# A change to a kernel

A Trainium2 kernel in raw Bass. Each change is traced through the code before it is run; then its result is given, and at the end why.

## The inputs

From the reference program:

~~~python
kernel_name = 'mk_decoder_postln_d1_seqx_r4_95dfd9'
~~~

The reference program's inputs, by name, type and shape:

~~~text
x: float32 [16, 256, 512]
ctx_2048: float32 [16, 256, 512]
L0_attn_Wq: float32 [512, 512]
L0_attn_Wk: float32 [512, 512]
L0_attn_Wv: float32 [512, 512]
L0_attn_Wo: float32 [512, 512]
L0_attn_bo: float32 [512]
L0_attn_lq1: float32 [16]
L0_attn_lq2: float32 [16]
L0_attn_lk1: float32 [16]
L0_attn_lk2: float32 [16]
L0_xattn_decay: float32 [1, 16, 1]
L0_ffn_W_fc: float32 [2048, 512]
L0_ffn_W_proj: float32 [512, 2048]
~~~

## The kernel

This version passes the check below. Parts that the changes do not touch are left out, as marked.

~~~python
from contextlib import ExitStack
import concourse.bass as bass
from concourse import mybir
import numpy as np
F32 = mybir.dt.float32
F32R = mybir.dt.float32r
BF16 = mybir.dt.bfloat16
I32 = mybir.dt.int32
ALU = mybir.AluOpType
ACT = mybir.ActivationFunctionType
AX = mybir.AxisListType.X
P = 128
B, S, D = 16, 256, 512
T = B * S
SB = 512
NSB = T // SB
TT = SB // P
KC = D // P
H = 16
HD = D // H
QD = HD // 2
LANES = P // H
G = SB // LANES
HID = 2048
HC = HID // P
WGROUP = 64
FMAX = float(np.finfo(np.float32).max)
# ... lines 28 to 30 left out
QSCALE = float(QD) ** -0.5
SCAN_SCALE = 2.0 ** -20
SCAN_CLAMP = 2.0 ** 59
SCAN_VAR_MAX = FMAX / D * SCAN_SCALE ** 2
RSQRT_MAGIC = 1597463007.0
# ... lines 36 to 41 stand in the diff
    if m >= 2:
        return [ap]
# ... lines 44 to 48 left out
def program(nc, x_in, ctx_in, wq, wk, wv, wo, bo, lq1, lq2, lk1, lk2, decay, w_fc, w_proj, out):
    x_t = x_in.rearrange("b s d -> (b s) d").rearrange("(i t p) d -> i p t d", i=NSB, p=P)
    ctx_t = ctx_in.rearrange("b s d -> (b s) d").rearrange("(i t p) d -> i p t d", i=NSB, p=P)
# ... lines 52 to 61 stand in the diff
    w2_scr = nc.dram_tensor("w2_scr", [P, HC, D], F32, kind="Internal").ap()
    with ExitStack() as stack:
# ... lines 64 to 71 stand in the diff
                spot[r] = region[r]
        def sb(r, name, shape, dt):
            size = int(np.prod(shape[1:])) * (2 if dt == BF16 else 4)
            where = spot[r]
            spot[r] += (size + 31) // 32 * 32
            return nc.alloc_sbuf_tensor_at(name, shape, dt, offset=where)
# ... lines 78 to 87 left out
        o_ms = sb("s", "o_ms", [P, G], F32)
        o_rs = sb("s", "o_rs", [P, G], F32)
        nt1 = sb("s", "nt1", [P, G], F32)
        nt2 = sb("s", "nt2", [P, G], F32)
        gsum = sb("s", "gsum", [P, 2 * D // WGROUP], F32)
# ... lines 93 to 103 left out
        wl = sb("x", "wl", [P, 3, KC, D], F32R)
        xth = sb("x", "xth", [P, KC, SB], F32R)
        xtl = sb("x", "xtl", [P, KC, SB], F32R)
        xa = sb("x", "xa", [P, TT, D], F32)
        f_sb = sb("x", "f_sb", [P, 3, SB], F32)
# ... lines 109 to 124 stand in the diff
        w_raw = sb("y", "w_raw", [P, 4, KC, D], F32)
        wo_st = sb("z", "wo_st", [P, 2, KC, D], F32R)
        restart()
        woh = sb("x", "woh", [P, KC, D], F32R)
        wol = sb("x", "wol", [P, KC, D], F32R)
# ... lines 130 to 149 left out
        ps_f = stack.enter_context(nc.psum_tensor("ps_f", [P, 2, 512], F32))
        ps_s = stack.enter_context(nc.psum_tensor("ps_s", [P, 4, 512], F32))
        ps_o = stack.enter_context(nc.psum_tensor("ps_o", [P, 512], F32))
        ps_t = stack.enter_context(nc.psum_tensor("ps_t", [P, 512], F32))
# ... lines 154 to 158 left out
        zeroed = sem("zeroed")
# ... lines 160 to 163 left out
        f_ps, f_ev = sem("f_ps"), sem("f_ev")
# ... lines 165 to 173 stand in the diff
        av_cp, av_sq = sem("av_cp"), sem("av_sq")
# ... lines 175 to 184 stand in the diff
        wo_ld, bo_ld, dec_ld, w1_ld = (sem(n) for n in ("wo_ld", "bo_ld", "dec_ld", "w1_ld"))
# ... lines 186 to 212 left out
        O_STEPS = 2 + RSQRT_STEPS
# ... lines 214 to 218 left out
        def rsqrt(step, y, x, t1, t2):
            step(nc.vector.tensor_scalar(y.bitcast(I32), x.bitcast(I32), -0.5, RSQRT_MAGIC, ALU.mult, ALU.add))
            for _ in range(3):
# ... lines 222 to 236 stand in the diff
            if isinstance(i, int) and i == 1:
                return ps_f[:, t % 2, :]
            return ps_o[:] if later(i) else (ps_f[:, 0, :], ps_f[:, 1, :], ps_o[:])[t % 3]
        def x2_bank(i, t):
            return ps_t[:] if t % 2 == 0 else ps_o[:] if later(i) else ps_f[:, 1, :]
# ... lines 242 to 257 left out
        def _(sp):
# ... lines 259 to 268 left out
            for part in range(2):
                sp.wait_ge(wtr_hi, 16)
                sp.wait_ge(wtr_lo, 16)
                sp.dma_start(wo_scr[part], wo_st[:, part, :, :].bitcast(F32)).then_inc(wo_wr, 16)
            def hold(*waits):
                for n, (signal, value) in enumerate(waits):
                    if n and not isinstance(value, int):
                        sp.sem_inc(passed, 1)
                    sp.wait_ge(signal, value)
            def f_written(i, chunks):
# ... lines 279 to 293 stand in the diff
                q_load(i, 0)
# ... lines 295 to 309 stand in the diff
            def w2_write(i):
                for r in range(2):
                    hold((wt_ev, at(i, 4, r + 3)))
                    sp.dma_start(w2_scr[:, bass.ds(i * 2 + r, 1), :],
                                 w_st[:, r:r + 1, :]).then_inc(wt_wr[r], 16)
            def body(i, do_2, do_1, do_o, last=False):
                if do_2:
                    v2_load(i - 2)
                if not later(i):
                    sp.dma_start(w_in[:].rearrange("p (r d) -> p r d", d=D), fc_t[i]).then_inc(wt_ld, 16)
                if not last:
                    hold((xt_ps, at(i, 4, 4)))
                    sp.dma_start(xa[:], x_t[i + 1]).then_inc(xa_ld, 16)
                if do_1:
                    first_half_load(i - 1)
                if later(i):
                    hold((wt_ps, at(i, 4, 0)))
                    sp.dma_start(w_in[:].rearrange("p (r d) -> p r d", d=D), fc_t[i]).then_inc(wt_ld, 16)
                    w2_write(i - 1)
# ... lines 329 to 335 stand in the diff
                hold((wt_ps, at(i, 4, 2)))
                sp.dma_start(w_in[:].rearrange("p (b n) -> p b n", b=4), proj_t[i]).then_inc(wt_ld, 16)
                for r in range(2):
                    hold((wt_ev, at(i, 4, r + 1)))
                    sp.dma_start(w1_scr[:, :, bass.ds(i * 256 + r * P, P)],
# ... lines 341 to 350 left out
            def load_first(i):
                sp.dma_start(cx[:], ctx_t[i]).then_inc(cx_ld, 16)
# ... lines 353 to 355 left out
            sp.dma_start(woh[:].bitcast(F32), wo_scr[0]).then_inc(wo_ld, 16)
            sp.dma_start(wol[:].bitcast(F32), wo_scr[1]).then_inc(wo_ld, 16)
            w2_write(NSB - 1)
            hold(*f_written(NSB - 1, (9, 10, 11)), *((w, at(NSB, 32, 0)) for w in wt_wr))
            sp.dma_start(bob[:], bo.rearrange("(a n) -> a n", a=1).to_broadcast([P, D])).then_inc(bo_ld, 16)
            sp.dma_start(xb[:], x_t[0]).then_inc(xb_ld, 16)
# ... lines 362 to 375 stand in the diff
            for half in (slice(0, 2), slice(2, 4)):
                sp.dma_start(w1[:, half, :].bitcast(F32), w1_scr[:, half, :]).then_inc(w1_ld, 16)
                if half.start == 0:
                    o_write(NSB - 2)
            hold((av_ps, at(NSB, 4, 0)))
            for half in (slice(0, HC // 2), slice(HC // 2, HC)):
                sp.dma_start(w2[:, half, :].bitcast(F32), w2_scr[:, half, :]).then_inc(w2_ld[half.start > 0], 16)
            o_write(NSB - 1)
            def body_b(i, prep, fin):
                if fin:
                    hold((o2_done, at(i, TT, 0)))
                    sp.dma_start(out_t[i - 1], res[:]).then_inc(out_wr, 16)
                if prep:
# ... lines 389 to 391 left out
                    sp.dma_start(xb[:], x_t[i + 2]).then_inc(xb_ld, 16)
# ... lines 393 to 402 left out
        def _(pe):
            pe.wait_ge(id_set, 2)
            for n in range(16):
# ... lines 406 to 410 left out
                for c in range(KC):
                    last = nc.tensor.transpose(ps_s[:, n % 4, c * P:(c + 1) * P],
# ... lines 413 to 416 left out
            def x_transpose(i, t):
# ... lines 418 to 427 left out
                for k in range(KC):
                    last = nc.tensor.transpose(x_bank(t)[:, k * P:(k + 1) * P], xa[:, t, k * P:(k + 1) * P], ident[:])
                last.then_inc(xt_ps, 1)
            def project(i, n, beside):
# ... lines 432 to 437 left out
                for k in range(KC):
                    for w, xx in ((wh, xth), (wh, xtl), (wl, xth)):
                        last = nc.tensor.matmul(ps_f[:, n % 2, :], w[:, n // 4, k, cols], xx[:, k, :],
                                                start=(k == 0 and xx is xth and w is wh),
                                                stop=(k == KC - 1 and w is wl))
                    if k == KC - 1:
                        last.then_inc(f_ps, 1)
                    beside(k)
            def scores(i, c, first, end):
                if first == 0:
                    if c % 2 == 0:
                        pe.wait_ge(qbd_ld, at(i, 256, 128 * (c // 2 + 1)))
                    if c == 0:
                        pe.wait_ge(k2_ld, at(i, 16, 16))
                    if c >= 2 or later(i):
                        pe.wait_ge(s_y, at(i, 4, c - 1))
# ... lines 454 to 472 stand in the diff
                            pe.wait_ge(s_y, at(NSB, 4, -1))
                        elif not (isinstance(i, int) and i == NSB - 2):
# ... lines 475 to 485 stand in the diff
            def w_transpose(i, u, r):
                pe.wait_ge(wt_ev, at(i, 4, 2 * u + r))
                if r == 0:
                    tiles = TT if u == 0 or isinstance(i, int) and i == NSB - 1 else 2 * TT - 1
                    pe.wait_ge(xt_hi, at(i, TT, tiles))
                    pe.wait_ge(xt_lo, at(i, TT, tiles))
                pe.wait_ge(wt_qs, at(i, 2, u + 1))
                for k in range(4):
# ... lines 494 to 497 left out
                    last = nc.tensor.transpose(ps_t[:, k * P:(k + 1) * P], src, ident[:])
                last.then_inc(wt_ps, 1)
            def woven_scores(i, half, first, end):
                for c in range(2):
                    a, b = max(first - 32 * c, 0), min(end - 32 * c, 32)
                    if a < b:
                        scores(i, 2 * half + c, a, b)
            def woven_mix(i, first, end):
                mix(i, first // 16, first % 16, (end - 1) % 16 + 1)
            def body(i, do_2, do_1, do_o):
                for t in range(TT):
                    x_transpose(i, t)
                    if do_2:
                        woven_scores(i - 2, 1, CUTS_2[t], CUTS_2[t + 1])
# ... lines 512 to 532 left out
            def ctx_transpose(i, t):
# ... lines 534 to 541 left out
                for k in range(KC):
                    last = nc.tensor.transpose(ps_t[:, k * P:(k + 1) * P], cx[:, t, k * P:(k + 1) * P], ident[:])
                last.then_inc(cx_ps, 1)
            def out_project(i, t, beside=None):
                if t == 0:
                    pe.wait_ge(ot_hi, i + 1)
# ... lines 548 to 559 stand in the diff
                    pe.wait_ge(xx_lo, TT)
# ... lines 561 to 564 left out
                rows = slice(t * P, (t + 1) * P)
                for k in range(KC):
                    for a, w in ((oth, woh), (oth, wol), (otl, woh)):
                        last = nc.tensor.matmul(proj_bank(i, t), a[:, k, rows], w[:, k, :],
# ... lines 569 to 574 left out
            def scan_transpose(i, t):
# ... lines 576 to 580 left out
                for k in range(KC):
                    last = nc.tensor.transpose(ps_t[:, k * P:(k + 1) * P], kv[:, k, t * P:(t + 1) * P], ident[:])
                last.then_inc(rs_ps, 1)
            def x2_transpose(i, t):
                bank = x2_bank(i, t)
# ... lines 586 to 635 left out
            def mean_square(i):
# ... lines 637 to 641 left out
                for t in range(TT):
                    last = nc.tensor.matmul(ps_t[:, t:t + 1], h_acc[:, t * P:(t + 1) * P], ones[:],
# ... lines 644 to 663 left out
            mix(NSB - 2, 2, 0, G // 4)
            x2_transpose(0, 0)
            x2_transpose(0, 1)
            scores(NSB - 1, 3, 0, G // 2)
# ... lines 668 to 674 stand in the diff
                out_project(1, t, lambda k: woven_mix(NSB - 1, 32 * (t - 2) + 8 * k, 32 * (t - 2) + 8 * (k + 1)))
# ... lines 676 to 699 left out
        def _(act):
            for n in range(16):
                act.wait_ge(wtr_ps, n + 1)
                m, k = n // 4, n % 4
                for high, raw in zip(weight_columns(m, weight_part(m, k, wh, 0), True),
                                     weight_columns(m, ps_s[:, k, :], False)):
                    last = nc.scalar.activation(high, raw, ACT.Copy, scale=QSCALE if m == 0 else 1.0)
# ... lines 707 to 709 left out
            def x_upper(i, t):
# ... lines 711 to 713 left out
                nc.scalar.activation(xth[:, :, t * P:(t + 1) * P], x_bank(t).rearrange("p (k t) -> p k t", k=KC),
                                     ACT.Copy).then_inc(xt_hi, 1)
            def f_copy(i, n):
# ... lines 717 to 746 stand in the diff
                    act.wait_ge(wt_wr[r], at(i, 32, 16 * u))
                nc.scalar.activation(w_st[:, r, :], ps_t[:], ACT.Copy).then_inc(wt_ev, 1)
            def body(i, do_2, do_1, do_o):
                for t in range(TT):
                    x_upper(i, t)
                if later(i):
# ... lines 753 to 761 stand in the diff
                    if n in W_FIRST:
# ... lines 763 to 770 left out
                        exps(i - 1, 1)
# ... lines 772 to 781 stand in the diff
                    act.wait_ge(op_ps, at(i, TT, 0))
                nc.scalar.activation(oth[:], ot[:], ACT.Copy).then_inc(ot_hi, 1)
            def ctx_square(i, t):
# ... lines 785 to 787 left out
                nc.scalar.activation(kv[:, :, t * P:(t + 1) * P], ps_t[:].rearrange("p (k t) -> p k t", k=KC),
                                     ACT.Square).then_inc(cx_sq, 1)
# ... lines 790 to 861 left out
        def _(v):
            for n in range(16):
# ... lines 864 to 866 left out
                for low, high, raw in zip(weight_columns(m, weight_part(m, k, wl, 1), True),
                                          weight_columns(m, weight_part(m, k, wh, 0), True),
                                          weight_columns(m, ps_s[:, k, :], False)):
                    last = nc.vector.scalar_tensor_tensor(out=low, in0=raw, scalar=QSCALE if m == 0 else 1.0,
# ... lines 871 to 880 left out
            nc.vector.tensor_scalar(lam[:], lam[:], LAM_INIT, None, ALU.add).then_inc(lam_step, 1)
            v.wait_ge(lam_step, 4)
            def x_lower(i, t):
                v.wait_ge(xt_ps, at(i, TT, t + 1))
                v.wait_ge(xt_hi, at(i, TT, t + 1))
                cols = slice(t * P, (t + 1) * P)
                nc.vector.tensor_tensor(xtl[:, :, cols], x_bank(t).rearrange("p (k t) -> p k t", k=KC),
                                        xth[:, :, cols].bitcast(F32), ALU.subtract).then_inc(xt_lo, 1)
# ... lines 889 to 901 stand in the diff
                v.wait_ge(s_cap, at(i, 4, c + 1))
                nc.vector.scalar_tensor_tensor(out=y, in0=y, scalar=FMAX,
                                               in1=mx.unsqueeze(2).to_broadcast([P, G // 2, 2 * H]),
                                               op0=ALU.min, op1=ALU.subtract).then_inc(s_sub, 1)
            def soft_second(i, c):
                s, gh = c // 2, c % 2
                groups = slice(gh * (G // 2), (gh + 1) * (G // 2))
                inv = row_inv[:, c % 2, :]
                v.wait_ge(s_exp, at(i, 4, c + 1))
                nc.vector.tensor_reduce(out=row_sum[:, c % 2, :], in_=sc[:, c % 2, :, :], op=ALU.add,
                                        axis=AX).then_inc(s_sum, 1)
# ... lines 913 to 937 stand in the diff
                def step(ins):
                    n[0] += 1
# ... lines 940 to 958 stand in the diff
                if u == 1:
# ... lines 960 to 993 stand in the diff
                v.wait_ge(ot_hi, i + 1)
                if later(i):
                    v.wait_ge(op_ps, at(i, TT, 0))
                nc.vector.tensor_tensor(otl[:], ot[:], oth[:].bitcast(F32), ALU.subtract).then_inc(ot_lo, 1)
            def add_projection(i, t):
                v.wait_ge(op_ps, at(i, TT, t + 1))
                v.wait_ge(xb_bias, at(i, TT, t + 1))
                nc.vector.tensor_tensor(xb[:, t, :], proj_bank(i, t), xb[:, t, :], ALU.add).then_inc(y_done, 1)
                v.wait_ge(y_done, at(i, TT, t + 1))
                nc.vector.bn_stats(stats[:, t, :], xb[:, t, :]).then_inc(y_st, 1)
            def norm(i, sem_, per, first, ready, src, dst, done, eps=LN_EPS, scale=None, var_max=None, parts=stats):
                n = [first]
                def step(ins):
                    n[0] += 1
                    ins.then_inc(sem_, 1)
                    v.wait_ge(sem_, at(i, per, n[0]))
# ... lines 1010 to 1061 left out
            def hidden_rms(i):
                n = [0]
                def step(ins):
                    n[0] += 1
                    ins.then_inc(m_step, 1)
                    v.wait_ge(m_step, at(i, M_STEPS, n[0]))
# ... lines 1068 to 1071 left out
            def add_hidden(i, t):
# ... lines 1073 to 1075 left out
                nc.vector.scalar_tensor_tensor(out=res[:, t, :], in0=res[:, t, :], scalar=h_rs[:, t:t + 1],
                                               in1=x2c[:, t, :], op0=ALU.mult, op1=ALU.add).then_inc(o1_done, 1)
                v.wait_ge(o1_done, at(i, TT, t + 1))
                nc.vector.bn_stats(o_stats[:, t, :], res[:, t, :]).then_inc(o1_st, 1)
            def out_norm(i):
                norm(i, m2_step, N_STEPS_LN, 0, o1_st, res, res, o2_done, parts=o_stats)
# ... lines 1082 to 1087 stand in the diff
            add_projection(0, 0)
            soft_second(NSB - 2, 2)
# ... lines 1090 to 1095 stand in the diff
            for c in (0, 1):
# ... lines 1097 to 1122 stand in the diff
            def body_b(i, prep, fin):
                for j in range(HC):
# ... lines 1125 to 1156 left out
        def _(pool):
            nc.gpsimd.memset(ident[:], 0.0).then_inc(id_set, 1)
            pool.wait_ge(id_set, 1)
            nc.gpsimd.affine_select(out=ident[:], in_=ident[:], compare_op=ALU.not_equal, fill=1.0, base=0,
                                    pattern=[[-1, P]], channel_multiplier=1).then_inc(id_set, 1)
            nc.gpsimd.memset(ones[:], 1.0).then_inc(const_ok, 1)
            pool.wait_ge(wtr_ps, 16)
# ... lines 1164 to 1188 stand in the diff
                        add_bias(i + 1, j)
                    pool.wait_ge(h_done, at(i, HC, j + 1))
                    src = h_sb[:, j % 4, :]
                    if j == 0:
                        if fin:
                            pool.wait_ge(ms_ps, i)
                        nc.gpsimd.tensor_tensor(h_acc[:], src, src, ALU.mult).then_inc(hq_done, 1)
# ... lines 1196 to 1218 left out
~~~

## The check

Each version is built for the chip and then run in the instruction-level simulator with its race detector on. The run must end, and the outputs must be finite and agree with the reference within bounds. A version can fail by a data race, a semaphore race, a deadlock, NaN or inf, wrong values, a read of memory that it has not written, or a refusal by the build. The simulator fills memory that was never written with NaN and refuses most reads of bytes that still belong to an earlier tile.

## Change 1, to the kernel above

~~~diff
--- before.py
+++ after.py
@@ -36,6 +36,8 @@
 RSQRT_STEPS = 10
 def at(i, per, k):
     return i * per + k
+def lane_slot(t):
+    return (t % 4) * 2 + t // 4
 def later(i):
     return not (isinstance(i, int) and i == 0)
 def weight_columns(m, ap, stored):
@@ -52,10 +54,9 @@
     out_t = out.rearrange("b s d -> (b s) d").rearrange("(i t p) d -> i p t d", i=NSB, p=P)
     fc_t = w_fc.rearrange("(i r p) d -> i p r d", i=NSB, p=P)
     proj_t = w_proj.rearrange("(b p) (i n) -> i p b n", p=P, i=NSB)
-    q_scr = nc.dram_tensor("q_scr", [NSB, LANES, D, G], F32, kind="Internal").ap()
+    q_scr = nc.dram_tensor("q_scr", [NSB, D, SB], F32, kind="Internal").ap()
     k_scr = nc.dram_tensor("k_scr", [NSB, LANES, D, G], F32, kind="Internal").ap()
     v_scr = nc.dram_tensor("v_scr", [NSB, LANES, D, G], F32, kind="Internal").ap()
-    d_scr = nc.dram_tensor("d_scr", [P, H * G], F32, kind="Internal").ap()
     o_scr = nc.dram_tensor("o_scr", [NSB, LANES, D, G], F32, kind="Internal").ap()
     wo_scr = nc.dram_tensor("wo_scr", [2, P, KC, D], F32, kind="Internal").ap()
     w1_scr = nc.dram_tensor("w1_scr", [P, KC, HID], F32, kind="Internal").ap()
@@ -64,8 +65,8 @@
         def sem(name):
             return stack.enter_context(nc.semaphore(name))
         base = (nc.sbuf_base + 31) // 32 * 32
-        region = {"x": base, "y": base + 92 * 1024, "z": base + 124 * 1024,
-                  "c": base + 156 * 1024, "s": base + 202 * 1024}
+        region = {"x": base, "y": base + 90 * 1024, "z": base + 122 * 1024,
+                  "c": base + 154 * 1024, "s": base + 202 * 1024}
         spot = dict(region)
         def restart():
             for r in "xyzc":
@@ -109,16 +110,15 @@
         w_in = sb("x", "w_in", [P, 2 * D], F32)
         w_b = sb("x", "w_b", [P, 2 * D], BF16)
         w_pos = sb("x", "w_pos", [P, 2 * D], BF16)
-        w_neg = sb("x", "w_neg", [P, 2 * D], BF16)
         w_st = sb("x", "w_st", [P, 2, D], F32)
         qbd = sb("y", "qbd", [P, LANES, H, G], F32)
         dbd = sb("z", "dbd", [P, LANES, H, G], F32)
         k2 = sb("c", "k2", [P, 2 * H, G], F32)
         v2 = sb("c", "v2", [P, HD, G], F32)
         sc = sb("c", "sc", [P, 2, G // 2, 2 * H], F32)
-        p1 = sb("c", "p1", [P, H, G], F32)
-        p2 = sb("c", "p2", [P, H, G // 2], F32)
-        diff = sb("c", "diff", [P, H, G], F32)
+        st = sb("c", "st", [P, G // 2, 2 * H], F32)
+        p1 = sb("c", "p1", [P, G, H], F32)
+        dt = sb("c", "dt", [P, H, G], F32)
         o_sb = sb("c", "o_sb", [P, HD, G], F32)
         o_sq = sb("c", "o_sq", [P, 2, SB], F32)
         restart()
@@ -165,9 +165,9 @@
         f_wr = [sem(f"f_wr{n}") for n in range(3)]
         qbd_ld = sem("qbd_ld")
         k2_ld, v2_ld, dbd_ld = sem("k2_ld"), sem("v2_ld"), sem("dbd_ld")
-        d_wr, o_wr = sem("d_wr"), sem("o_wr")
+        d_tr, o_wr = sem("d_tr"), sem("o_wr")
         s_ps = sem("s_ps")
-        s_neg, s_y, s_max, s_cap = sem("s_neg"), sem("s_y"), sem("s_max"), sem("s_cap")
+        s_neg, s_y, s_add, s_max, s_cap = (sem(n) for n in ("s_neg", "s_y", "s_add", "s_max", "s_cap"))
         s_sub, s_exp, s_sum = sem("s_sub"), sem("s_exp"), sem("s_sum")
         s_inv, s_lam, s_p2, s_diff = sem("s_inv"), sem("s_lam"), sem("s_p2"), sem("s_diff")
         av_ps = sem("av_ps")
@@ -175,10 +175,12 @@
         o_red = sem("o_red")
         o_step = sem("o_step")
         o_done = sem("o_done")
+        o_rdy = sem("o_rdy")
         wt_ld = sem("wt_ld")
         wt_b = sem("wt_b")
         wt_step = sem("wt_step")
         wt_pn = sem("wt_pn")
+        wt_sg = sem("wt_sg")
         wt_q, wt_qs = sem("wt_q"), sem("wt_qs")
         wt_ps, wt_ev = sem("wt_ps"), sem("wt_ev")
         wt_wr = [sem(f"wt_wr{n}") for n in range(2)]
@@ -222,15 +224,17 @@
                 step(nc.vector.tensor_tensor(t1, y, y, ALU.mult))
                 step(nc.vector.scalar_tensor_tensor(out=t2, in0=t1, scalar=-0.5, in1=x, op0=ALU.mult, op1=ALU.mult))
                 step(nc.vector.scalar_tensor_tensor(out=y, in0=t2, scalar=1.5, in1=y, op0=ALU.add, op1=ALU.mult))
-        CUTS_2 = [0, 5, 10, 15, 18, 22, 27, 32, 38, 43, 48, 54, 59, 64]
-        CUTS_1 = [0, 0, 0, 7, 13, 20, 26, 33, 39, 46, 52, 58, 64]
-        CUTS_M = [0, 6, 12, 16, 22, 28, 32, 38, 44, 48, 54, 60, 64]
+        CUTS_2 = [0, 0, 32, 32, 32, 32, 32, 32, 32, 32, 32, 32, 32, 64]
+        CUTS_1 = [0, 0, 0, 0, 32, 32, 32, 32, 32, 32, 32, 32, 64]
+        CUTS_M = [0, 0, 0, 0, 16, 16, 32, 32, 32, 32, 48, 48, 64]
         W_FIRST = (7, 8)
         W_SECOND = 1
         def mix_bank(i, c):
             if c % 2 == 0:
                 return ps_f[:, 0, :] if isinstance(i, int) and i == NSB - 2 else ps_s[:, 0, :]
             return ps_o[:]
+        def o_chunk(c):
+            return o_sb[:].rearrange("p e (j g) -> p e j g", j=4)[:, :, :, 4 * c:4 * (c + 1)]
         def x_bank(t):
             return ps_t[:] if t % 2 == 0 else ps_f[:, 0, :]
         def proj_bank(i, t):
@@ -279,15 +283,18 @@
                 return [(f_wr[n % 3], at(i, 64, 16 * (n // 3 + 1))) for n in chunks]
             def q_load(i, s):
                 for t in range(LANES):
-                    sp.dma_start(qbd[H * t:H * (t + 1), t, :, :],
-                                 q_scr[i, t, s * 256:(s + 1) * 256, :].rearrange("(d a) g -> d a g", a=H)
-                                 ).then_inc(qbd_ld, 16)
+                    sp.dma_start(qbd[H * t:H * (t + 1), lane_slot(t), :, :],
+                                 q_scr[i, s * 256:(s + 1) * 256, t * G:(t + 1) * G]
+                                 .rearrange("(d a) g -> d a g", a=H)).then_inc(qbd_ld, 16)
             def k2_load(i):
                 sp.dma_start(k2[:], k_scr[i].rearrange("t (d h) g -> (t d) h g", h=2 * H)).then_inc(k2_ld, 16)
             def v2_load(i):
                 hold(*([(av_ps, at(i, 4, 0))] if later(i) else []),
                      *f_written(i, (9, 10, 11)))
-                sp.dma_start(v2[:], v_scr[i].rearrange("t (h e) g -> (t h) e g", e=HD)).then_inc(v2_ld, 16)
+                for t in range(LANES):
+                    at_t = H * (2 * (t % 4) + t // 4)
+                    sp.dma_start(v2[at_t:at_t + H, :, :],
+                                 v_scr[i, t].rearrange("(h e) g -> h e g", e=HD)).then_inc(v2_ld, 16)
             def first_half_load(i):
                 hold((s_ps, at(i, 4, 0)) if later(i) else (zeroed, 2), *f_written(i, (0, 1, 5, 6, 7)))
                 k2_load(i)
@@ -295,15 +302,11 @@
             def second_half_load(i):
                 hold((s_ps, at(i, 4, 2)), *f_written(i, (2, 3)))
                 q_load(i, 1)
-            def diff_write(i):
-                hold((s_diff, at(i, 2, 2)))
-                sp.dma_start(d_scr, diff[:].rearrange("p h g -> p (h g)")).then_inc(d_wr, 16)
             def dbd_load(i):
-                hold((d_wr, at(i, 16, 16)))
+                hold((d_tr, i + 1))
                 for t in range(LANES):
                     sp.dma_start(dbd[H * t:H * (t + 1), t, :, :],
-                                 d_scr[H * t:H * (t + 1), :].rearrange("a (h g) -> h a g", g=G)
-                                 ).then_inc(dbd_ld, 16)
+                                 dt[H * t:H * (t + 1), :, :]).then_inc(dbd_ld, 16)
             def o_write(i):
                 hold((o_done, i + 1))
                 sp.dma_start(o_scr[i].rearrange("t (a e) g -> (t a) e g", e=HD), o_sb[:]).then_inc(o_wr, 16)
@@ -329,7 +332,6 @@
                 if do_o:
                     o_write(i - 3)
                 if do_2:
-                    diff_write(i - 2)
                     dbd_load(i - 2)
                 if do_1:
                     second_half_load(i - 1)
@@ -362,14 +364,12 @@
             v2_load(NSB - 2)
             o_write(NSB - 3)
             first_half_load(NSB - 1)
-            diff_write(NSB - 2)
             dbd_load(NSB - 2)
             second_half_load(NSB - 1)
             hold((ot_hi, 1), (ot_lo, 1), (op_ps, TT), (cx_ps, TT))
             load_first(1)
             hold((x2_done, TT))
             sp.dma_start(xb[:], x_t[1]).then_inc(xb_ld, 16)
-            diff_write(NSB - 1)
             v2_load(NSB - 1)
             dbd_load(NSB - 1)
             hold((s_ps, at(NSB, 4, 0)))
@@ -454,19 +454,20 @@
                     before = 0 if isinstance(i, int) and i == NSB - 1 else 3
                     if c == 2 and later(i):
                         pe.wait_ge(av_cp, at(i - 1, 4, before))
-                        pe.wait_ge(av_sq, at(i - 1, 4, before))
-                bank = ps_s[:, 2 * (c % 2):2 * (c % 2) + 2, :].rearrange("p b (g h) -> p (b g) h", h=2 * H)
-                for g in range(first, end):
-                    gg = (c % 2) * (G // 2) + g
-                    last = nc.tensor.matmul(bank[:, g, :], qbd[:, :, :, gg].rearrange("p a b -> p (a b)"),
-                                            k2[:, :, gg], start=True, stop=True)
+                for n in range(first, end):
+                    gq, j = n // 4, n % 4
+                    g = j * 16 + (c % 2) * 8 + gq
+                    last = nc.tensor.matmul(ps_s[32 * j:32 * (j + 1), 2 * (c % 2) + gq // 4,
+                                                 (gq % 4) * P:(gq % 4 + 1) * P],
+                                            k2[:, :, g], qbd[:, :, :, g].rearrange("p a b -> p (a b)"),
+                                            start=True, stop=True)
                 if end == G // 2:
                     last.then_inc(s_ps, 1)
             def mix(i, c, first, end):
                 if first == 0:
                     if c == 0:
                         pe.wait_ge(dbd_ld, at(i, 128, 128))
-                        pe.wait_ge(v2_ld, at(i, 16, 16))
+                        pe.wait_ge(v2_ld, at(i, 128, 128))
                         if isinstance(i, int) and i == NSB - 2:
                             pe.wait_ge(y_done, TT)
                         if isinstance(i, int) and i == NSB - 1:
@@ -475,11 +476,12 @@
                             pe.wait_ge(s_y, at(i + 1, 4, 1))
                     if c >= 2 or later(i):
                         pe.wait_ge(av_cp, at(i, 4, c - 1))
-                        pe.wait_ge(av_sq, at(i, 4, c - 1))
-                for g in range(first, end):
-                    gg = c * (G // 4) + g
-                    last = nc.tensor.matmul(mix_bank(i, c)[:, g * HD:(g + 1) * HD],
-                                            dbd[:, :, :, gg].rearrange("p a b -> p (a b)"), v2[:, :, gg],
+                for n in range(first, end):
+                    gq, jj = n // 4, n % 4
+                    b8, b7 = jj // 2, jj % 2
+                    last = nc.tensor.matmul(mix_bank(i, c)[32 * jj:32 * (jj + 1), gq * P:(gq + 1) * P],
+                                            v2[:, :, jj * 16 + 4 * c + gq],
+                                            dbd[:, :, :, (4 * c + gq) * 4 + b7 * 2 + b8].rearrange("p a b -> p (a b)"),
                                             start=True, stop=True)
                 if end == G // 4:
                     last.then_inc(av_ps, 1)
@@ -548,12 +550,10 @@
                     pe.wait_ge(ot_lo, i + 1)
                     if isinstance(i, int) and i == 1:
                         pe.wait_ge(av_cp, at(NSB - 1, 4, -1))
-                        pe.wait_ge(av_sq, at(NSB - 1, 4, -1))
                     if not later(i):
                         pe.wait_ge(wo_ld, 32)
                         pe.wait_ge(f_ev, at(NSB, 12, 0))
                         pe.wait_ge(av_cp, at(NSB - 2, 4, 0))
-                        pe.wait_ge(av_sq, at(NSB - 2, 4, 0))
                 elif isinstance(i, int) and i == 1:
                     pe.wait_ge(y_done, at(i, TT, t - 1))
                     pe.wait_ge(xx_hi, TT)
@@ -668,7 +668,7 @@
             x2_transpose(0, 2)
             x2_transpose(0, 3)
             mix(NSB - 2, 3, 0, G // 4)
-            pe.wait_ge(d_wr, 16 * NSB)
+            pe.wait_ge(d_tr, NSB)
             out_project(1, 0)
             out_project(1, 1)
             for t in (2, 3):
@@ -717,30 +717,37 @@
                 act.wait_ge(f_ps, at(i, 12, n + 1))
                 if n >= 3 or later(i):
                     act.wait_ge(f_wr[n % 3], at(i, 64, 16 * (n // 3)))
-                nc.scalar.activation(f_sb[:, n % 3, :], ps_f[:, n % 2, :], ACT.Copy).then_inc(f_ev, 1)
+                rows = slice((n % 4) * P, (n % 4 + 1) * P)
+                if n < 8:
+                    nc.scalar.activation(f_sb[:, n % 3, :], ps_f[:, n % 2, :], ACT.Copy).then_inc(f_ev, 1)
+                else:
+                    nc.scalar.activation(f_sb[:, n % 3, :].rearrange("p (l m g) -> p l m g", l=LANES, m=4),
+                                         ps_f[:, n % 2, :].rearrange("p (m l g) -> p l m g", l=LANES, m=4),
+                                         ACT.Copy).then_inc(f_ev, 1)
                 act.wait_ge(f_ev, at(i, 12, n + 1))
-                act.dma_start((q_scr, k_scr, v_scr)[n // 4][i, :, (n % 4) * P:(n % 4 + 1) * P, :]
-                              .rearrange("t f g -> f t g"),
-                              f_sb[:, n % 3, :].rearrange("p (t g) -> p t g", g=G)).then_inc(f_wr[n % 3], 16)
+                if n < 4:
+                    act.dma_start(q_scr[i, rows, :], f_sb[:, n % 3, :]).then_inc(f_wr[n % 3], 16)
+                else:
+                    act.dma_start((k_scr, v_scr)[n // 8][i, :, rows, :].rearrange("t f g -> f t g"),
+                                  f_sb[:, n % 3, :].rearrange("p (t g) -> p t g", g=G)).then_inc(f_wr[n % 3], 16)
             def exps(i, c):
                 act.wait_ge(s_sub, at(i, 4, c + 1))
                 nc.scalar.activation(sc[:, c % 2, :, :], sc[:, c % 2, :, :], ACT.Exp).then_inc(s_exp, 1)
             def mixed(i, c):
-                act.wait_ge(av_ps, at(i, 4, c + 1))
-                if c == 0 and later(i):
-                    act.wait_ge(o_wr, at(i, 16, 0))
-                nc.scalar.activation(o_sb[:, :, c * 16:(c + 1) * 16], mix_bank(i, c).rearrange("p (g e) -> p e g", e=HD),
-                                     ACT.Copy).then_inc(av_cp, 1)
+                act.wait_ge(av_cp, at(i, 4, c + 1))
                 if c >= 2:
                     act.wait_ge(o_red, at(i, 4, c - 1))
-                nc.scalar.activation(o_sq[:, c % 2, :], mix_bank(i, c), ACT.Square).then_inc(av_sq, 1)
+                nc.scalar.activation(o_sq[:, c % 2, :].rearrange("p (j g e) -> p j g e", j=4, e=HD),
+                                     o_chunk(c).rearrange("p e j g -> p j g e"), ACT.Square).then_inc(av_sq, 1)
             def w_round(i, u):
                 act.wait_ge(wt_ld, at(i, 32, 16 * (u + 1)))
                 if u == 1:
                     act.wait_ge(wt_pn, at(i, 2, 1))
                 elif later(i):
                     act.wait_ge(wt_pn, at(i, 2, 0))
-                nc.scalar.activation(w_b[:], w_in[:], ACT.Copy).then_inc(wt_b, 1)
+                nc.scalar.activation(w_b[:], w_in[:], ACT.Abs).then_inc(wt_b, 1)
+                act.wait_ge(wt_b, at(i, 2, u + 1))
+                nc.scalar.activation(w_in[:], w_in[:], ACT.Sign).then_inc(wt_sg, 1)
             def w_copy(i, u, r):
                 act.wait_ge(wt_ps, at(i, 4, 2 * u + r + 1))
                 if u == 1 or later(i):
@@ -753,9 +760,10 @@
                     w_copy(i - 1, 1, 0)
                 if do_2:
                     exps(i - 2, 2)
+                if do_o:
+                    mixed(i - 3, 2)
+                    mixed(i - 3, 3)
                 for n in range(12):
-                    if do_2 and n >= 9:
-                        mixed(i - 2, n - 9)
                     f_copy(i, n)
                     if do_2 and n == 2:
                         exps(i - 2, 3)
@@ -772,10 +780,13 @@
                     if n == W_SECOND and later(i):
                         w_copy(i - 1, 1, 1)
                 if do_2:
-                    mixed(i - 2, 3)
+                    mixed(i - 2, 0)
+                    mixed(i - 2, 1)
             phase_a(act, body)
             for r in range(2):
                 w_copy(NSB - 1, 1, r)
+            mixed(NSB - 3, 2)
+            mixed(NSB - 3, 3)
             def out_upper(i):
                 act.wait_ge(ot_ld, at(i, 64, 64))
                 if later(i):
@@ -889,13 +900,16 @@
             def soft_first(i, c):
                 y = sc[:, c % 2, :, :]
                 mx = row_max[:, c % 2, :]
-                bank = ps_s[:, 2 * (c % 2):2 * (c % 2) + 2, :].rearrange("p b (g h) -> p (b g) h", h=2 * H)
                 v.wait_ge(s_ps, at(i, 4, c + 1))
-                nc.vector.tensor_scalar(y, bank, 0.0, -FMAX, ALU.min, ALU.max).then_inc(s_neg, 1)
+                nc.vector.transpose(st[:].rearrange("p g h -> p (g h)"),
+                                    ps_s[:, 2 * (c % 2):2 * (c % 2) + 2, :].rearrange("p b n -> p (b n)")
+                                    ).then_inc(s_y, 1)
+                v.wait_ge(s_y, at(i, 4, c + 1))
+                nc.vector.tensor_scalar(y, st[:], 0.0, -FMAX, ALU.min, ALU.max).then_inc(s_neg, 1)
                 v.wait_ge(s_neg, at(i, 4, c + 1))
-                nc.vector.scalar_tensor_tensor(out=y, in0=bank, scalar=0.0, in1=y, op0=ALU.max,
-                                               op1=ALU.add).then_inc(s_y, 1)
-                v.wait_ge(s_y, at(i, 4, c + 1))
+                nc.vector.scalar_tensor_tensor(out=y, in0=st[:], scalar=0.0, in1=y, op0=ALU.max,
+                                               op1=ALU.add).then_inc(s_add, 1)
+                v.wait_ge(s_add, at(i, 4, c + 1))
                 nc.vector.tensor_reduce(out=mx, in_=y, op=ALU.max, axis=AX).then_inc(s_max, 1)
                 v.wait_ge(s_max, at(i, 4, c + 1))
                 nc.vector.tensor_scalar(mx, mx, FMAX, None, ALU.min).then_inc(s_cap, 1)
@@ -913,25 +927,36 @@
                 v.wait_ge(s_sum, at(i, 4, c + 1))
                 nc.vector.reciprocal(inv, row_sum[:, c % 2, :]).then_inc(s_inv, 1)
                 v.wait_ge(s_inv, at(i, 4, c + 1))
-                kept = sc[:, c % 2, :, s * H:(s + 1) * H].rearrange("p g h -> p h g")
+                kept = sc[:, c % 2, :, s * H:(s + 1) * H]
                 if s == 0:
-                    nc.vector.tensor_tensor(p1[:, :, groups], kept, inv.unsqueeze(1).to_broadcast([P, H, G // 2]),
+                    nc.vector.tensor_tensor(p1[:, groups, :], kept, inv.unsqueeze(2).to_broadcast([P, G // 2, H]),
                                             ALU.mult).then_inc(s_lam, 1)
                     v.wait_ge(s_lam, at(i, 4, c + 1))
                     return
                 nc.vector.tensor_scalar(inv, inv, lam[:], None, ALU.mult).then_inc(s_lam, 1)
                 v.wait_ge(s_lam, at(i, 4, c + 1))
-                nc.vector.tensor_tensor(p2[:], kept, inv.unsqueeze(1).to_broadcast([P, H, G // 2]),
+                nc.vector.tensor_tensor(st[:, :, 0:H], kept, inv.unsqueeze(2).to_broadcast([P, G // 2, H]),
                                         ALU.mult).then_inc(s_p2, 1)
                 v.wait_ge(s_p2, at(i, 2, gh + 1))
-                if gh == 0 and later(i):
-                    v.wait_ge(d_wr, 16 * i)
-                nc.vector.tensor_tensor(diff[:, :, groups], p1[:, :, groups], p2[:],
+                nc.vector.tensor_tensor(p1[:, groups, :], p1[:, groups, :], st[:, :, 0:H],
                                         ALU.subtract).then_inc(s_diff, 1)
+            def diff_turn(i):
+                v.wait_ge(s_diff, at(i, 2, 2))
+                if later(i):
+                    v.wait_ge(dbd_ld, at(i, 128, 0))
+                nc.vector.transpose(dt[:].rearrange("p a (n m) -> p n m a", m=2),
+                                    p1[:].rearrange("p g h -> p (g h)").rearrange("p (n m a) -> p n m a", m=2, a=H)
+                                    ).then_inc(d_tr, 1)
+            def mixed_turn(i, c):
+                v.wait_ge(av_ps, at(i, 4, c + 1))
+                if c == 0 and later(i):
+                    v.wait_ge(o_wr, at(i, 16, 0))
+                nc.vector.transpose(o_chunk(c).rearrange("p e j g -> p g j e"),
+                                    mix_bank(i, c).rearrange("p (g j e) -> p g j e", g=4, j=4)).then_inc(av_cp, 1)
             def square_sum(i, c):
                 v.wait_ge(av_sq, at(i, 4, c + 1))
-                nc.vector.tensor_reduce(out=o_ms[:, c * 16:(c + 1) * 16],
-                                        in_=o_sq[:, c % 2, :].rearrange("p (g e) -> p g e", e=HD), op=ALU.add,
+                nc.vector.tensor_reduce(out=o_ms[:].rearrange("p (j g) -> p j g", j=4)[:, :, 4 * c:4 * (c + 1)],
+                                        in_=o_sq[:, c % 2, :].rearrange("p (j g e) -> p j g e", j=4, e=HD), op=ALU.add,
                                         axis=AX).then_inc(o_red, 1)
             def rms_scale(i):
                 n = [0]
@@ -940,19 +965,18 @@
                     ins.then_inc(o_step, 1)
                     v.wait_ge(o_step, at(i, O_STEPS, n[0]))
                 v.wait_ge(o_red, at(i, 4, 4))
+                if later(i):
+                    v.wait_ge(o_done, i)
                 step(nc.vector.tensor_scalar(o_ms[:], o_ms[:], 1.0 / HD, LN_EPS, ALU.mult, ALU.add))
                 rsqrt(step, o_rs[:], o_ms[:], nt1[:], nt2[:])
                 step(nc.vector.tensor_scalar(o_rs[:], o_rs[:], 1.0 - LAM_INIT, None, ALU.mult))
                 assert n[0] == O_STEPS
-                v.wait_ge(av_cp, at(i, 4, 4))
-                nc.vector.tensor_tensor(o_sb[:], o_sb[:], o_rs[:].unsqueeze(1).to_broadcast([P, HD, G]),
-                                        ALU.mult).then_inc(o_done, 1)
             def w_signs(i, u):
                 n = [0]
                 def step(ins):
                     n[0] += 1
                     ins.then_inc(wt_step, 1)
-                    v.wait_ge(wt_step, at(i, 8, 4 * u + n[0]))
+                    v.wait_ge(wt_step, at(i, 6, 3 * u + n[0]))
                 wb = w_b[:].rearrange("p (q w) -> p q w", w=WGROUP)
                 thr = gthr[:].unsqueeze(2).to_broadcast([P, 2 * D // WGROUP, WGROUP])
                 v.wait_ge(wt_b, at(i, 2, u + 1))
@@ -960,34 +984,40 @@
                     v.wait_ge(wt_qs, at(i, 2, 1))
                 elif later(i):
                     v.wait_ge(wt_qs, at(i, 2, 0))
-                step(nc.vector.tensor_reduce(out=gsum[:], in_=wb, op=ALU.add, axis=AX, apply_absolute_value=True))
+                step(nc.vector.tensor_reduce(out=gsum[:], in_=wb, op=ALU.add, axis=AX))
                 step(nc.vector.tensor_scalar(gscale[:], gsum[:], 1.0 / WGROUP, 1e-8, ALU.mult, ALU.max))
                 step(nc.vector.tensor_scalar(gthr[:], gscale[:], 257.0 / 512.0, None, ALU.mult))
-                step(nc.vector.tensor_tensor(w_pos[:].rearrange("p (q w) -> p q w", w=WGROUP), wb, thr, ALU.is_gt))
-                nc.vector.scalar_tensor_tensor(out=w_neg[:].rearrange("p (q w) -> p q w", w=WGROUP), in0=wb,
-                                               scalar=-1.0, in1=thr, op0=ALU.mult, op1=ALU.is_gt).then_inc(wt_pn, 1)
+                nc.vector.tensor_tensor(w_pos[:].rearrange("p (q w) -> p q w", w=WGROUP), wb, thr,
+                                        ALU.is_gt).then_inc(wt_pn, 1)
             def body(i, do_2, do_1, do_o):
                 for t in range(TT):
                     x_lower(i, t)
                 if do_2:
                     soft_first(i - 2, 2)
                 if do_o:
+                    square_sum(i - 3, 2)
+                    square_sum(i - 3, 3)
                     rms_scale(i - 3)
                 if do_2:
                     soft_first(i - 2, 3)
                     soft_second(i - 2, 2)
                     soft_second(i - 2, 3)
+                    diff_turn(i - 2)
                 w_signs(i, 0)
                 if do_1:
                     soft_first(i - 1, 0)
                     soft_second(i - 1, 0)
                     soft_first(i - 1, 1)
                     soft_second(i - 1, 1)
-                for c in range(4):
-                    if do_2:
-                        square_sum(i - 2, c)
-                    if c == 1:
-                        w_signs(i, 1)
+                if do_2:
+                    mixed_turn(i - 2, 0)
+                    mixed_turn(i - 2, 1)
+                    square_sum(i - 2, 0)
+                    square_sum(i - 2, 1)
+                w_signs(i, 1)
+                if do_2:
+                    mixed_turn(i - 2, 2)
+                    mixed_turn(i - 2, 3)
             phase_a(v, body)
             def out_lower(i):
                 v.wait_ge(ot_ld, at(i, 64, 64))
@@ -1082,6 +1112,8 @@
             def x1_norm(i):
                 norm(i, n_step, 2 * N_STEPS, 0, y_st, xb, xb, x1_done, scale=SCAN_SCALE)
             v.wait_ge(dec_ld, 64)
+            square_sum(NSB - 3, 2)
+            square_sum(NSB - 3, 3)
             rms_scale(NSB - 3)
             out_lower(0)
             soft_first(NSB - 2, 2)
@@ -1090,6 +1122,7 @@
             add_projection(0, 1)
             soft_first(NSB - 2, 3)
             soft_second(NSB - 2, 3)
+            diff_turn(NSB - 2)
             add_projection(0, 2)
             add_projection(0, 3)
             x1_norm(0)
@@ -1097,26 +1130,33 @@
                 soft_first(NSB - 1, c)
                 soft_second(NSB - 1, c)
                 scan(0, (2 * c, 2 * c + 1))
+            mixed_turn(NSB - 2, 0)
+            mixed_turn(NSB - 2, 1)
             square_sum(NSB - 2, 0)
             square_sum(NSB - 2, 1)
             for t in range(TT):
                 add_scan(0, t)
             soft_first(NSB - 1, 2)
             x2_norm(0)
+            mixed_turn(NSB - 2, 2)
             x2_lower(0, 0)
             x2_lower(0, 1)
             soft_second(NSB - 1, 2)
             out_lower(1)
             soft_first(NSB - 1, 3)
             soft_second(NSB - 1, 3)
+            diff_turn(NSB - 1)
             x2_lower(0, 2)
             x2_lower(0, 3)
+            mixed_turn(NSB - 2, 3)
             square_sum(NSB - 2, 2)
             square_sum(NSB - 2, 3)
             rms_scale(NSB - 2)
             for t in (0, 2):
                 add_projection(1, t)
                 add_projection(1, t + 1)
+                mixed_turn(NSB - 1, t)
+                mixed_turn(NSB - 1, t + 1)
                 square_sum(NSB - 1, t)
                 square_sum(NSB - 1, t + 1)
             rms_scale(NSB - 1)
@@ -1164,25 +1204,35 @@
             nc.gpsimd.memset(qbd[:], 0.0).then_inc(zeroed, 1)
             pool.wait_ge(wo_wr, 32)
             nc.gpsimd.memset(dbd[:], 0.0).then_inc(zeroed, 1)
+            def o_scale(i):
+                pool.wait_ge(o_step, at(i, O_STEPS, O_STEPS))
+                pool.wait_ge(av_cp, at(i, 4, 4))
+                nc.gpsimd.tensor_tensor(o_sb[:], o_sb[:], o_rs[:].unsqueeze(1).to_broadcast([P, HD, G]),
+                                        ALU.mult).then_inc(o_done, 1)
             def body(i, do_2, do_1, do_o):
+                if do_o:
+                    o_scale(i - 3)
                 for u in range(2):
                     pool.wait_ge(wt_pn, at(i, 2, u + 1))
-                    pool.wait_ge(wt_step, at(i, 8, 4 * (u + 1)))
-                    nc.gpsimd.tensor_tensor(w_pos[:], w_pos[:], w_neg[:], ALU.subtract).then_inc(wt_q, 1)
-                    pool.wait_ge(wt_q, at(i, 2, u + 1))
-                    nc.gpsimd.tensor_tensor(w_in[:].rearrange("p (q w) -> p q w", w=WGROUP),
+                    pool.wait_ge(wt_step, at(i, 6, 3 * (u + 1)))
+                    nc.gpsimd.tensor_tensor(w_pos[:].rearrange("p (q w) -> p q w", w=WGROUP),
                                             w_pos[:].rearrange("p (q w) -> p q w", w=WGROUP),
                                             gscale[:].unsqueeze(2).to_broadcast([P, 2 * D // WGROUP, WGROUP]),
-                                            ALU.mult).then_inc(wt_qs, 1)
+                                            ALU.mult).then_inc(wt_q, 1)
+                    pool.wait_ge(wt_q, at(i, 2, u + 1))
+                    pool.wait_ge(wt_sg, at(i, 2, u + 1))
+                    nc.gpsimd.tensor_tensor(w_in[:], w_in[:], w_pos[:], ALU.mult).then_inc(wt_qs, 1)
             phase_a(pool, body)
             def add_bias(i, t):
                 if t == 0:
                     pool.wait_ge(xb_ld, at(i, 16, 16))
                 nc.gpsimd.tensor_tensor(xb[:, t, :], xb[:, t, :], bob[:], ALU.add).then_inc(xb_bias, 1)
+            o_scale(NSB - 3)
             pool.wait_ge(bo_ld, 16)
             for i in range(2):
                 for t in range(TT):
                     add_bias(i, t)
+                o_scale(NSB - 2 + i)
             def body_b(i, prep, fin):
                 for j in range(HC):
                     if j < TT and prep and later(i):
~~~

### Trace

1. Hunks in order.
- `lane_slot(t)` added; `q_scr` becomes [NSB, D, SB]; `d_scr` removed.
- Regions y, z, c start 2 KiB earlier. `w_neg`, `p2`, `diff` go; `st`, `dt` arrive; `p1` becomes [P, G, H].
- Semaphores: `d_wr`→`d_tr`; new `s_add`, `o_rdy` (no visible use), `wt_sg`.
- CUTS tables get lumped slots; `o_chunk` added.
- SP: `q_load` slots, `v2_load` as 8 DMAs, `dbd_load` straight from `dt`, `diff_write` gone.
- PE: scores and mix become M=32 column-tiled matmuls.
- ACT: V chunk permutation, `mixed` squares `o_sb`, `w_round` does Abs and Sign.
- DVE: transposes in `soft_first`, `diff_turn`, `mixed_turn`; `w_signs` shortened.
- Pool: `o_scale`, sign times scaled mask.

2. Space, in KiB, with G=64. Region c: k2 8, v2 8, sc 8, st 4, p1 4, dt 4, o_sb 8, o_sq 4 = 48 = 49152 bytes, and 202−154 = 48. Region x: wl 24, xth 8, xtl 8, xa 8, f_sb 6, w_in 4, w_b 2, w_pos 2, w_st 4 = 66; `wh`, used like `wl`, adds 24, giving 90 = 92160 bytes. That fits exactly. y and z keep 32 each for `qbd` and `dbd`. The later layout in lines 130–149 is left out.

3. Does the scores layout still mean the same? `k2[:, :, g]` gives 32 output rows at 32j; `qbd[:, :, :, g]` gives 128 columns (slot, head), with g = 16j+8(c%2)+gq. For n=0: j=0, g=0; n=17: gq=4, j=1, bank +1, column 0; n=31: gq=7, j=3, last 128 columns. Transposed in 32×32 blocks, the row is 32j+16(t//4)+h and the group index is gq·4+t%4, because the slot is (t%4)·2+t//4. Keys land on the last axis, where `tensor_reduce` runs. Each row holds one query's 32 keys.

4. `diff_turn`: row (j, t//4, h), group (cg, t%4) becomes row (j, t%2, kh), free index cg·4+2·((t%4)//2)+t//4. `dbd_load` copies block 2j+t%2. `mix` uses jj=2·b8+b7 and column cg·4+2·b7+b8, so jj=t//2. For V, token t·64+16j+cg = 128m+16l+cg gives m=t//2, l=4(t%2)+j; `v2` row block 2(l%4)+l//4 = 2j+t%2, free jj·16+cg. The two agree. Sample: t=5, j=2 gives l=6, row block 5, jj=2, and dbd block 5. `mixed_turn` then yields row 32jj+16(t%2)+h = 16t+h and `o_sb[:, e, 16j+cg]`, the old order. `o_ms` uses the same j,g slice.

5. PSUM flags: every rewritten matmul, in `scores` and `mix`, has `start=True, stop=True`. The Trainium skill (PSUM page) says such a start clears bits over bank × written quadrants; as nothing accumulates later, data already written remains. Neighbouring j matmuls use different column tiles, not different row tiles, so sharing a bank is legal.

6. Bank reuse: `s_y` now rises on the transpose, the only DVE read of `ps_s` for scores, so PE's `s_y` waits still cover it. Mix banks are now read by DVE alone (`av_cp`); ACT squares SBUF, so the removed `av_sq` waits on PE guarded nothing remaining. `scores(i,2)` waits av_cp(i−1)≥3, covering the even mix in `ps_s[:, 0, :]`. `mix(i,0)` waits `s_y` of the next block's first chunk in the general case.

7. Counters: `v2_ld` is 8·16=128 on both sides. `dbd_ld` stays 128. `wt_step` is 3 per u: V waits at(i,6,…), Pool 3 then 6. `d_tr` is one per block; SP waits i+1.

8. WAR on `dt`: `diff_turn` waits dbd_ld at(i,128,0), all earlier loads. `dbd` itself: `v2_load(i)` waits av_ps at(i,4,0) earlier on the same SP queue. `st` is rewritten by `soft_second` only after the `s_add` wait, and `soft_first(i-1,0)` follows `diff_turn`'s `s_diff` wait. These close.

9. `o_sb`: Pool's `o_scale` waits the full `o_step`, which follows o_red=4, hence all ACT squares; `mixed_turn(i,0)` waits o_wr for i blocks. `o_rs` is rewritten only after `v.wait_ge(o_done, i)`. `o_sq[0]` for the next block is written after av_cp, which V raises after `rms_scale` waited o_red.

10. Weights: Abs→`wt_b`, Sign→`wt_sg`, Pool waits `wt_sg` before the in-place product. V overwrites `w_pos` only after `wt_qs`. One possible numeric change: `w_pos` is BF16, so the scaled mask is stored as bf16. If `gscale` is F32 this is at most about 2^-8 relative. The 257/512 threshold points to bf16 arithmetic in the reference; the dtype line is left out. Not an evident failure.

11. Steady-trip deadlock? V: `mixed_turn(0)`, `(1)`, then `square_sum(0)`, which needs ACT's `mixed` after f_copy 11. PE's later mixes need av_cp of 1 and 2, already raised. `w_signs(i,1)` needs `w_round(i,1)`, which waits `wt_ld` for its load, wt_pn of u=0 and its own `wt_b`. No cycle is visible. In the next trip `scores(i-1,2)` waits `mixed_turn(i-2,2)`, which V reaches after `w_signs(i,1)`; the placement of `w_round` on ACT is left out.

12. Tail: Pool runs `add_bias(0)`, `o_scale(NSB-2)`, `add_bias(1)`; V does `rms_scale(NSB-2)` before `add_projection(1,0)`, so Pool is released. `out_project(1,0)` waits av_cp 4(NSB−1)−1, i.e. `mixed_turn(NSB-2,2)`, which V issues before `diff_turn(NSB-1)`. Mixes 2 and 3 of the last block need `mixed_turn(NSB-1,0)` and `(1)`, placed after the first two projections. ACT's tail order is left out.

13. Empty slots: `CUTS_M` now begins 0,0,0,0,16. `woven_mix(i,0,0)` would compute end (−1)%16+1 = 16 and issue a full mix with an extra `av_ps`. `woven_scores` guards with `if a < b`; `woven_mix` does not. The caller in lines 512–532 is left out, so whether it skips empty ranges cannot be seen.

14. Weighing: the permutations, counts, sizes and visible orders close. The riskiest new access is the DVE read of mix banks, closed by PE's `av_cp` waits. Open points are the empty `CUTS_M` slots, which would first show as a race on reissued mixes, and the hidden ACT tail order. No fault follows from printed lines alone, so a pass is the likelier forecast.

Verdict before the run: it passes the check (chance of passing: 62 in 100).

### Result

The version failed with a data race.

~~~text
RaceCondition: Single-core race (core 0)
WRITE(v2_87) without proper synchronization with prior op READ(v2_87) which is PE instruction #820, but this WRITE is only synchronized with PE instructions through #816. The current op is SDMA packets on HWDGE queue of SP (qSPDynamicHW) engines 0,1,2,3,4,5,6,7,8,9,10,11,12,13,14,15 (#84 on engine 0).
Prior Instruction I-1697 :  PE Matmult out=[dt.float32@ps_o_set:[[512, 32], [1, 128]]] in=[dt.float32@dbd_85_set+16:[[8192, 128], [64, 128]], dt.float32@v2_87_set+4:[[2048, 128], [64, 32]]] start_tensor_calc=True stop_tensor_calc=True tile_size=(128, 32) tile_position=(0, 0) 
Current Instruction I-273 :  SP DMACopy out=[dt.float32@v2_87_set:[[2048, 16], [1, 2048]], R64[SP_bcreg0_lo:SP_bcreg0_hi]] in=[dt.float32@v_scr_set:R[SP_tmp_271][[2048, 16], [1, 2048]], R64[SP_bcreg0_lo:SP_bcreg0_hi]] queue=qSPDynamicHW mode=Copy oob_is_err=True cce_op=AluOpType.bypass single_packet=False ant_dge_precooked=True  update:S[v2_ld]+=16
~~~

## Trying a fix

Step 13. PE #820 matches `mix(i, 1, ...)` at n=0: `ps_o`, `v2` offset 4. The surplus `av_ps` counts likely free `v2_load(i)`, SP #84, with PE known only through #816. Empty `CUTS_M` ranges must issue nothing; guarding `woven_mix` covers every caller.

~~~diff
--- before.py
+++ after.py
@@ -506,5 +506,6 @@
                         scores(i, 2 * half + c, a, b)
             def woven_mix(i, first, end):
-                mix(i, first // 16, first % 16, (end - 1) % 16 + 1)
+                if first < end:
+                    mix(i, first // 16, first % 16, (end - 1) % 16 + 1)
             def body(i, do_2, do_1, do_o):
                 for t in range(TT):
~~~

With the guard each block raises `av_ps` exactly four times, so `v2_load` waits for all mixes that read `v2`. Every nonempty `CUTS_M` range is one whole chunk, and the tail calls are unaffected. No memory or semaphore is added. The risk is a fault the early race hid, above all in the left-out ACT order or the DVE turns of the tail; the printed waits there close, which leaves a pass more likely. Chance of passing: 70 in 100.

The patched version failed with a data race.

~~~text
RaceCondition: Single-core race (core 0)
WRITE(st_89) without proper synchronization with prior op READ(st_89) which is DVE instruction #638, but this WRITE is only synchronized with DVE instructions through #637.
Prior Instruction I-6081 : DVE TensorTensor wait:S[s_p2]>=15 out=[dt.float32@p1_90_set:[[1024, 128], [1, 512]]] in=[dt.float32@p1_90_set:[[1024, 128], [1, 512]], dt.float32@st_89_set:[[1024, 128], [32, 32], [1, 16]]] op=AluOpType.subtract  update:S[s_diff]++1
Current Instruction I-6087 : DVE StreamTranspose wait:S[s_ps]>=32 out=[dt.float32@st_89_set:[[1024, 128], [1, 1024]]] in=[dt.float32@ps_s_set+1024:[[2048, 128], [1, 1024]]]  update:S[s_y]++1
~~~

### A second try, on top of the first

The first fault is gone; the race on `st` that it hid now shows. The prior op waits `s_p2` at 15: block 7, `gh` 0, so it is the subtraction in `soft_second(NSB - 1, 2)`, DVE #638, which reads `st`. The next writer of `st` is the transpose of `soft_first(NSB - 1, 3)`, which waits `s_ps` at 32. Between them `out_lower(1)` waits for no DVE instruction as late as #638, so DVE is known only through #637, the `s_p2` product. Change 1 set this off by reusing `st` in place of `p2`. In `phase_a` both `soft_first` calls for chunks 2 and 3 precede `soft_second` for these chunks. A repair must wait for `s_diff` before `st` is rewritten. Placed at the end of `soft_second`, the wait covers every order of calls; inside `soft_first(i, 3)` it would deadlock the loop body.

~~~diff
--- before.py
+++ after.py
@@ -942,4 +942,5 @@
                 nc.vector.tensor_tensor(p1[:, groups, :], p1[:, groups, :], st[:, :, 0:H],
                                         ALU.subtract).then_inc(s_diff, 1)
+                v.wait_ge(s_diff, at(i, 2, gh + 1))
             def diff_turn(i):
                 v.wait_ge(s_diff, at(i, 2, 2))
~~~

`s_diff` rises twice a block, so `at(i, 2, gh + 1)` is exactly the count of the subtraction just issued, and the wait depends on nothing later. It cannot deadlock, and every later write of `st` is ordered behind that read. Counts and space stay the same. What remains is the end of the tail, with `diff_turn(NSB - 1)`, the last mixes and the left-out ACT order, and the values, none of them yet checked by a run. Chance of passing: 73 in 100.

The patched version passed the check.

The run confirms both edits together under the check, not on a chip; the first alone did not pass, and the second alone was not run. The second orders the named read before the rewrite of `st`, but makes V wait after each subtraction, before its next instruction; a `v.wait_ge` on `s_diff` before the tail's `soft_first(NSB - 1, 3)` would be narrower, untried. The first try inferred the `CUTS_M` call, which is unprinted. Its "the printed waits there close" was false: the `st` rewrite lacked one. The second try's "must wait for `s_diff`" was too strict: a wait on any later DVE compute instruction would also cover the read, as the `y_done` wait in `add_projection(0, 1)` does before `soft_first(NSB - 2, 3)`.

## Why change 1 failed

The first rule comes from the code: `av_ps` may rise once per finished chunk, because `v2_load` counts four per block. The old `CUTS_M` strictly increased, so the unguarded `woven_mix` never met an empty range. On a chip the semaphore would pass early too, and V for later chunks can be replaced while still needed.

The second rule comes from the check: a compute instruction that rewrites a buffer needs a wait or an explicit drain that reaches its last reader, even on one engine. Before the change, `p2` was apart from the buffer that `soft_first` writes.

The trace in hindsight. Step 13 found the mechanism, then left it open because the caller is unprinted. The printed code leaned the other way: `woven_scores(i - 2, 1, CUTS_2[t], CUTS_2[t + 1])` passes an empty slot at t=0 and relies on the callee's `if a < b`.

Counting the new list gives 8 empty slots beside 4 full ones, hence 12 increments where 4 are expected if the unprinted caller visits every slot. That the guard alone removed the race on `v2` shows that empty slots were reached.

Step 7 recounted `v2_ld`, `dbd_ld`, `wt_step` and `d_tr` but not `av_ps`. Step 8 closed the refill of `dbd` on an `av_ps` wait, assuming that 4 meant four different chunks; no step checked the refill of `v2`, which rests on the same wait. Steps 6 and 11 did not test the same count. Step 14's "No fault follows from printed lines alone" gave this too little weight.

Step 8 also closed `st` on the order of the loop body. In the tail, `soft_first(NSB - 1, 3)` follows `soft_second(NSB - 1, 2)` with only `out_lower(1)` between, and `diff_turn` comes later. These lines are all printed, so step 8's "These close" and step 14's "No fault follows from printed lines alone" were false for `st`. The patched version guards the empty range and waits for each subtraction.

To carry over. When a schedule table gains empty slots, run the helper with first equal to end: modular arithmetic on the end can turn an empty range into a full one. Then recount every semaphore that the helper raises against the waits that use it. When a buffer takes a second use, check each order of calls, the tail's included, for a wait that covers its last reader.
